# A change to a kernel

A Trainium2 kernel in Tile. Each change is traced through the code before it is run; then its result is given, and at the end why.

## The reference

~~~python
import numpy as np
import jax
import jax.numpy as jnp
def _softmax(x, axis=-1):
    return jax.nn.softmax(x, axis=axis)
def _gelu(x):
    return jax.nn.gelu(x, approximate=True)
def _silu(x):
    return jax.nn.silu(x)
def _sigmoid(x):
    return jax.nn.sigmoid(x)
def _layernorm(x, axis=-1, eps=1e-05):
    m = jnp.mean(x, axis=axis, keepdims=True)
    v = jnp.var(x, axis=axis, keepdims=True)
    return (x - m) / jnp.sqrt(v + eps)
def _scatter_add(tgt, idx, src, axis=0):
    return tgt.at[idx].add(src)
def _segment_sum(src, seg, n):
    return jax.ops.segment_sum(src, seg, n)
kernel_name = 'mk_adaln_d1_jaxref_r8_7e6d00'
def setup_inputs(seed: int=0):
    np.random.seed(seed)
    _w = jnp.asarray
    def _L0_attn_setup():
        import jax, jax.numpy as jnp
        import numpy as np
        B, S, D = (8, 256, 128)
        EPS = 1e-07
        def _loc_weights(steps):
            idx = jnp.arange(steps)
            location = jnp.abs(idx[None, :] - idx[:, None]).astype(jnp.float32)
            lw = 1.0 / (location + EPS) * (location != 0).astype(jnp.float32)
            return lw
        key = jax.random.key(seed)
        kx, kw = jax.random.split(key)
        x = jax.random.normal(kx, (B, S, D), dtype=jnp.float32)
        limit = float(np.sqrt(6.0 / (D + D)))
        W = jax.random.uniform(kw, (D, D), dtype=jnp.float32, minval=-limit, maxval=limit)
        b = jnp.zeros((D,), dtype=jnp.float32)
        return {'x': x, 'W': W, 'b': b}
    _L0_attn_in = _L0_attn_setup()
    def _L0_ffn_setup():
        import jax, jax.numpy as jnp
        import numpy as np
        D_MODEL, D_FF, N_EXPERTS, TOP_K = (128, 512, 8, 2)
        BATCH, SEQ = (2, 256)
        key = jax.random.key(seed)
        ks = jax.random.split(key, 10)
        s = 0.02
        return {'x': jax.random.normal(ks[0], (BATCH, SEQ, D_MODEL), jnp.float32), 'Wg': jax.random.normal(ks[1], (D_MODEL, N_EXPERTS), jnp.float32) * s, 'W1': jax.random.normal(ks[2], (N_EXPERTS, D_MODEL, D_FF), jnp.float32) * s, 'b1': jnp.zeros((N_EXPERTS, D_FF), jnp.float32), 'W2': jax.random.normal(ks[3], (N_EXPERTS, D_FF, D_MODEL), jnp.float32) * s, 'b2': jnp.zeros((N_EXPERTS, D_MODEL), jnp.float32), 'Ws1': jax.random.normal(ks[4], (D_MODEL, D_FF), jnp.float32) * s, 'bs1': jnp.zeros((D_FF,), jnp.float32), 'Ws2': jax.random.normal(ks[5], (D_FF, D_MODEL), jnp.float32) * s, 'bs2': jnp.zeros((D_MODEL,), jnp.float32)}
    _L0_ffn_in = _L0_ffn_setup()
    _L0_c = _w((lambda *s: np.random.randn(*s).astype(np.float32) * 0.05)(8, 128))
    _L0_wmod = _w((lambda *s: np.random.randn(*s).astype(np.float32) * 0.05)(128, 6 * 128) * 128 ** (-0.5))
    _d = {'L0_attn_x': _L0_attn_in['x'], 'L0_attn_W': _L0_attn_in['W'], 'L0_attn_b': _L0_attn_in['b'], 'L0_ffn_Wg': _L0_ffn_in['Wg'], 'L0_ffn_W1': _L0_ffn_in['W1'], 'L0_ffn_b1': _L0_ffn_in['b1'], 'L0_ffn_W2': _L0_ffn_in['W2'], 'L0_ffn_b2': _L0_ffn_in['b2'], 'L0_ffn_Ws1': _L0_ffn_in['Ws1'], 'L0_ffn_bs1': _L0_ffn_in['bs1'], 'L0_ffn_Ws2': _L0_ffn_in['Ws2'], 'L0_ffn_bs2': _L0_ffn_in['bs2'], 'L0_c': _L0_c, 'L0_wmod': _L0_wmod}
    _x0 = _d['L0_attn_x']
    _d['L0_attn_x'] = jax.random.normal(jax.random.fold_in(jax.random.key(seed), 1), (8, 1024, 128), dtype=_x0.dtype)
    del _x0
    return _d
def reference(L0_attn_x, L0_attn_W, L0_attn_b, L0_ffn_Wg, L0_ffn_W1, L0_ffn_b1, L0_ffn_W2, L0_ffn_b2, L0_ffn_Ws1, L0_ffn_bs1, L0_ffn_Ws2, L0_ffn_bs2, L0_c, L0_wmod):
    def _L0_attn_ref(x, W, b):
        import jax, jax.numpy as jnp
        import numpy as np
        B, S, D = (8, 256, 128)
        EPS = 1e-07
        def _loc_weights(steps):
            idx = jnp.arange(steps)
            location = jnp.abs(idx[None, :] - idx[:, None]).astype(jnp.float32)
            lw = 1.0 / (location + EPS) * (location != 0).astype(jnp.float32)
            return lw
        steps = x.shape[1]
        x_tran = jnp.matmul(x, W) + b
        weights = jnp.einsum('bsd,btd->bst', x_tran, x)
        lw = _loc_weights(steps)
        weights = jnp.exp(jnp.tanh(weights * lw))
        off_diag = 1.0 - jnp.eye(steps, dtype=weights.dtype)
        weights = weights * off_diag
        weights = weights / (jnp.sum(weights, axis=-1, keepdims=True) + EPS)
        return jnp.matmul(weights, x)
    def _L0_ffn_ref(x, Wg, W1, b1, W2, b2, Ws1, bs1, Ws2, bs2):
        import jax, jax.numpy as jnp
        import numpy as np
        D_MODEL, D_FF, N_EXPERTS, TOP_K = (128, 512, 8, 2)
        BATCH, SEQ = (2, 256)
        B, S, D = x.shape
        xf = x.reshape(B * S, D)
        T = B * S
        logits = xf @ Wg
        top_vals, top_idx = jax.lax.top_k(logits, TOP_K)
        top_w = jax.nn.softmax(top_vals, axis=-1)
        combine = jnp.zeros((T, N_EXPERTS), x.dtype).at[jnp.arange(T)[:, None], top_idx].add(top_w)
        h = jax.nn.relu(jnp.einsum('td,edf->tef', xf, W1) + b1)
        sparse = jnp.einsum('te,tef,efd->td', combine, h, W2)
        sparse = sparse + combine @ b2
        shared = jax.nn.relu(xf @ Ws1 + bs1) @ Ws2 + bs2
        out = sparse + shared
        return out.reshape(B, S, D)
    x = L0_attn_x
    mod = (_silu(L0_c) @ L0_wmod).reshape(L0_c.shape[0], 6, 1, -1)
    sa, ca, ga, sb, cb, gb = (mod[:, 0], mod[:, 1], mod[:, 2], mod[:, 3], mod[:, 4], mod[:, 5])
    ga = (2 * (ga >= 0) - 1) * jnp.maximum(jnp.abs(ga), 0.25)
    gb = (2 * (gb >= 0) - 1) * jnp.maximum(jnp.abs(gb), 0.25)
    h = _layernorm(x, axis=-1) * (1 + ca) + sa
    x = x + ga * _L0_attn_ref(h, L0_attn_W, L0_attn_b)
    h = _layernorm(x, axis=-1) * (1 + cb) + sb
    x = x + gb * _L0_ffn_ref(h, L0_ffn_Wg, L0_ffn_W1, L0_ffn_b1, L0_ffn_W2, L0_ffn_b2, L0_ffn_Ws1, L0_ffn_bs1, L0_ffn_Ws2, L0_ffn_bs2)
    return x
_drawn_inputs = setup_inputs
def setup_inputs(seed=0):
    import zlib
    import numpy as np
    out = dict(_drawn_inputs(seed))
    spreads = {'L0_attn_b': (0.0, 0.8),
     'L0_ffn_b1': (0.0, 0.8),
     'L0_ffn_b2': (0.0, 0.462),
     'L0_ffn_bs1': (0.0, 0.8),
     'L0_ffn_bs2': (0.0, 0.336)}
    factors = {'L0_attn_W': 8.0,
     'L0_ffn_Wg': 2.872,
     'L0_ffn_W1': 5.207,
     'L0_ffn_W2': 4.073,
     'L0_ffn_Ws1': 3.706,
     'L0_ffn_Ws2': 2.849}
    for name, (base, spread) in spreads.items():
        noise = np.random.default_rng([zlib.crc32(name.encode()), seed]).standard_normal(out[name].shape)
        drawn = base * np.exp(spread * noise) if base else spread * noise
        out[name] = jnp.asarray(drawn.astype(out[name].dtype))
    for name, factor in factors.items():
        out[name] = (out[name] * factor).astype(out[name].dtype)
    return out
~~~

## The kernel

This version passes the check below.

~~~python
from contextlib import ExitStack
import concourse.bass as bass
import concourse.tile as tile
from concourse import mybir
from concourse.masks import make_identity
from concourse._compat import with_exitstack
F32 = mybir.dt.float32
F32R = mybir.dt.float32r
BF16 = mybir.dt.bfloat16
I32 = mybir.dt.int32
AF = mybir.ActivationFunctionType
ALU = mybir.AluOpType
AX = mybir.AxisListType
PSUM = bass.MemoryType.PSUM
DRAM = bass.MemoryType.DRAM
LN_EPS = 1e-5
ATT_EPS = 1e-7
FLOOR = 0.25
LOWEST = -3.0e38
MAGIC = 0x5F3759DF
NOWHERE = 1 << 20
@with_exitstack
def kernel_body(
    ctx: ExitStack,
    tc: tile.TileContext,
    x: bass.AP,
    W: bass.AP,
    b_attn: bass.AP,
    Wg: bass.AP,
    W1: bass.AP,
    b1: bass.AP,
    W2: bass.AP,
    b2: bass.AP,
    Ws1: bass.AP,
    bs1: bass.AP,
    Ws2: bass.AP,
    bs2: bass.AP,
    c: bass.AP,
    wmod: bass.AP,
    out: bass.AP,
):
    nc = tc.nc
    B, S, D = x.shape
    E, _, DFF = W1.shape
    P = 128
    K = 2
    assert D == P
    NB = S // P
    H = 512
    NH = S // H
    HB = H // P
    FC = DFF // P
    G = 256
    GB = G // P
    NTOK = B * S
    CAP = NTOK + G
    NT = (NTOK * K + E * (G - 1)) // G
    R = D + 2
    NROW = E * CAP + G
    O_B1, O_W2 = 2 * DFF, 2 * DFF + FC
    O_B2 = O_W2 + FC * D
    WR = O_B2 + D
    PE, POOL = mybir.EngineType.PE, mybir.EngineType.Pool
    const = ctx.enter_context(tc.tile_pool(name="const", bufs=1))
    p1 = ctx.enter_context(tc.tile_pool(name="p1", bufs=1))
    p2 = ctx.enter_context(tc.tile_pool(name="p2", bufs=2))
    p3 = ctx.enter_context(tc.tile_pool(name="p3", bufs=3))
    p4 = ctx.enter_context(tc.tile_pool(name="p4", bufs=4))
    p8 = ctx.enter_context(tc.tile_pool(name="p8", bufs=8))
    small = ctx.enter_context(tc.tile_pool(name="small", bufs=2))
    dram = ctx.enter_context(tc.tile_pool(name="dram", bufs=1, space=DRAM))
    ps_mm = ctx.enter_context(tc.tile_pool(name="ps_mm", bufs=3, space=PSUM))
    ps_av = ctx.enter_context(tc.tile_pool(name="ps_av", bufs=3, space=PSUM))
    ps_tp = ctx.enter_context(tc.tile_pool(name="ps_tp", bufs=2, space=PSUM))
    def bank_mm(name: str):
        return ps_mm.tile([P, H], F32, tag="mm", name=name)
    def bank_av(name: str):
        return ps_av.tile([P, H], F32, tag="av", name=name)
    def bank_tp(name: str):
        return ps_tp.tile([P, H], F32, tag="tp", name=name)
    SOON = 400
    rows_d = dram.tile([NROW, R], F32, name="rows_d")
    res_d = dram.tile([NTOK * K, D], F32, name="res_d")
    wblk_d = dram.tile([E * P, WR], F32, name="wblk_d")
    mod_d = dram.tile([B, 6 * D], F32, name="mod_d")
    lw1_d = dram.tile([2 * S], F32, name="lw1_d")
    lwx_d = dram.tile([P * 2 * S], F32, name="lwx_d")
    wblk_v = wblk_d.rearrange("(e p) c -> e p c", p=P)
    NV = E * FC + FC + 1
    R_BS1, R_BA = E * FC, E * FC + FC
    x1s = [const.tile([P, NB, D], F32, name=f"x1_{b}") for b in range(B)]
    def load_x(b: int):
        nc.sync.dma_start(x1s[b], x[b].rearrange("(n p) d -> p n d", p=P))
    x_0 = x[0].rearrange("(n p) d -> p n d", p=P)
    nc.sync.dma_start(x1s[0][:, 0:HB, :], x_0[:, 0:HB, :])
    nc.sync.dma_start(x1s[0][:, HB:NB, :], x_0[:, HB:NB, :])
    crow = p4.tile([B, P], F32, tag="sh", name="crow")
    nc.scalar.dma_start(crow, c)
    wmod_sb = p4.tile([P, 6 * D], F32, tag="wt", name="wmod_sb")
    nc.scalar.dma_start(wmod_sb[:, 0 : 2 * D], wmod[:, 0 : 2 * D])
    W_sb = p4.tile([P, D], F32, tag="wt", name="W_sb")
    nc.sync.dma_start(W_sb, W)
    load_x(1)
    nc.sync.dma_start(wmod_sb[:, 2 * D : 6 * D], wmod[:, 2 * D : 6 * D])
    vrows = p4.tile([NV, P], F32, tag="wt", name="vrows")
    nc.sync.dma_start(vrows[R_BA:NV, :], b_attn.rearrange("(o p) -> o p", o=1))
    nc.sync.dma_start(vrows[0:R_BS1, :], b1.rearrange("e (f p) -> (e f) p", p=P))
    nc.sync.dma_start(vrows[R_BS1:R_BA, :], bs1.rearrange("(f p) -> f p", p=P))
    t_f = const.tile([P, 1], F32, name="t_f")
    nc.gpsimd.memset(t_f, 0.0)
    nc.scalar.activation(t_f, t_f, AF.Exp)
    LOFF = S - P
    LN = LOFF + S
    LW = 2 * S
    LC = LW // P
    off_i = p4.tile([P, LC], I32, tag="sh", name="off_i")
    nc.gpsimd.iota(off_i, pattern=[[1, LC]], base=-S, channel_multiplier=LC)
    ident = const.tile([P, P], F32, name="ident")
    make_identity(nc, ident)
    off = p4.tile([P, LC], F32, tag="sh", name="off")
    lw1 = p4.tile([P, LC], F32, tag="sh", name="lw1")
    with tc.high_priority():
        nc.vector.tensor_copy(off, off_i)
        nc.vector.scalar_tensor_tensor(off, off, -1.0, off, op0=ALU.mult, op1=ALU.max)
        nc.vector.tensor_scalar_add(lw1, off, ATT_EPS)
        nc.vector.reciprocal(lw1, lw1)
        lw_ready = nc.vector.scalar_tensor_tensor(
            lw1, off, 0.0, lw1, op0=ALU.not_equal, op1=ALU.mult
        )
    nc.scalar.dma_start(lw1_d.rearrange("(p c) -> p c", c=LC), lw1)
    nc.scalar.dma_start(
        lwx_d.rearrange("(p w) -> p w", w=LW), lw1_d.partition_broadcast(P)
    )
    lw = const.tile([P, LN], F32, name="lw")
    lw_read = nc.sync.dma_start(
        lw,
        lwx_d[P : P + P * (LW - 1)].rearrange("(p w) -> p w", w=LW - 1)[:, 0:LN],
    )
    offdiag = const.tile([P, P], F32, name="offdiag")
    nc.gpsimd.memset(offdiag, 1.0)
    nc.gpsimd.affine_select(
        out=offdiag,
        in_=offdiag,
        compare_op=ALU.not_equal,
        fill=0.0,
        base=0,
        pattern=[[-1, P]],
        channel_multiplier=1,
    )
    pc = bank_tp("pc")[:, :B]
    nc.tensor.transpose(pc, crow, ident[:B, :B])
    siluT = const.tile([P, B], F32, name="siluT")
    exp_c = nc.scalar.activation(siluT, pc, AF.Exp, scale=-1.0)
    mod0 = p4.tile([P, 2, D], F32, tag="sh", name="mod0")
    def first_modulation():
        nc.vector.tensor_scalar_add(siluT, siluT, 1.0)
        nc.vector.reciprocal(siluT, siluT)
        nc.vector.tensor_mul(siluT, siluT, pc)
        sbc = p4.tile([P, P], F32, tag="sh", name="sbc")
        nc.vector.tensor_copy(sbc, siluT[:, 0:1].to_broadcast([P, P]))
        pm0 = bank_tp("pm0")[:, : 2 * D]
        nc.tensor.matmul(pm0, sbc, wmod_sb[:, 0 : 2 * D], start=True, stop=True)
        mod0 = p4.tile([P, 2, D], F32, tag="sh", name="mod0")
        nc.vector.tensor_copy(mod0[:, 0, :], pm0[:, 0:D])
        nc.vector.tensor_scalar_add(mod0[:, 1, :], pm0[:, D : 2 * D], 1.0)
        mods[0] = mod0
    def floored(g, sgn):
        nc.vector.tensor_scalar(sgn, g, 0.0, 2.0, op0=ALU.is_ge, op1=ALU.mult)
        nc.vector.tensor_scalar_add(sgn, sgn, -1.0)
        nc.vector.scalar_tensor_tensor(g, g, -1.0, g, op0=ALU.mult, op1=ALU.max)
        nc.vector.scalar_tensor_tensor(g, g, FLOOR, sgn, op0=ALU.max, op1=ALU.mult)
    mods = {}
    def load_mod(b: int):
        t = p2.tile([P, 5, D], F32, tag="mod", name=f"mod_{b}")
        nc.sync.dma_start(
            t.rearrange("p j d -> p (j d)"), mod_d[b, 0 : 5 * D].partition_broadcast(P)
        )
        mods[b] = t
    gb = const.tile([P, B, D], F32, name="gb")
    cols = const.tile([P, NV], F32, name="cols")
    def vectors():
        pcol = bank_tp("pcol")
        nc.tensor.transpose(pcol[:, :NV], vrows, ident[:NV, :NV])
        nc.vector.tensor_copy(cols, pcol[:, :NV])
    def modulations():
        mrow = p3.tile([B, 6, D], F32, tag="hid", name="mrow")
        for j in range(2):
            pm = bank_tp(f"pm_{j}")
            nc.tensor.matmul(
                pm[:B, : 3 * D],
                siluT,
                wmod_sb[:, 3 * j * D : 3 * (j + 1) * D],
                start=True,
                stop=True,
            )
            nc.vector.tensor_copy(
                mrow[:, 3 * j : 3 * (j + 1), :].rearrange("b j d -> b (j d)"),
                pm[:B, : 3 * D],
            )
        msgn = p4.tile([B, D], F32, tag="sh", name="msgn")
        for j in (1, 4):
            nc.vector.tensor_scalar_add(mrow[:, j, :], mrow[:, j, :], 1.0)
        for j in (2, 5):
            floored(mrow[:, j, :], msgn)
        nc.sync.dma_start(mod_d, mrow.rearrange("b j d -> b (j d)"))
        nc.sync.dma_start(gb, mod_d[:, 5 * D : 6 * D].partition_broadcast(P))
    def soon():
        return tc.high_priority(offset=SOON)
    def split(hi, lo, src, eng=nc.vector):
        nc.scalar.copy(hi, src)
        eng.tensor_sub(lo, src, hi.bitcast(F32))
    W_hi = const.tile([P, D], F32R, name="W_hi")
    W_lo = const.tile([P, D], F32R, name="W_lo")
    with tc.issue_after(exp_c.ins):
        split(W_hi, W_lo, W_sb, nc.gpsimd)
    def normalize(dst, src, kind: str, name: str, nact: int = NB, then=None):
        st = small.tile([P, NB, nc.vector.BN_STATS_DIM], F32, tag=f"st{kind}", name=f"st_{name}")
        mv = small.tile([P, NB, nc.vector.BN_AGGR_DIM], F32, tag=f"mv{kind}", name=f"mv_{name}")
        for i in range(NB):
            nc.vector.bn_stats(st[:, i, :], src[:, i, :])
            nc.vector.bn_aggr(mv[:, i, :], st[:, i, :])
        if then:
            then()
        v = small.tile([P, NB], F32, tag=f"v{kind}", name=f"v_{name}")
        nc.vector.tensor_scalar_add(v, mv[:, :, 1], LN_EPS)
        y = small.tile([P, NB], F32, tag=f"y{kind}", name=f"y_{name}")
        a = small.tile([P, NB], F32, tag=f"a{kind}", name=f"a_{name}")
        yi, vi = y.bitcast(I32), v.bitcast(I32)
        nc.vector.tensor_scalar(yi, vi, 1, None, op0=ALU.arith_shift_right)
        nc.vector.tensor_scalar(yi, yi, -1, MAGIC, op0=ALU.mult, op1=ALU.add)
        for _ in range(3):
            nc.vector.tensor_mul(a, y, y)
            nc.vector.scalar_tensor_tensor(a, a, -0.5, v, op0=ALU.mult, op1=ALU.mult)
            nc.vector.scalar_tensor_tensor(y, a, 1.5, y, op0=ALU.add, op1=ALU.mult)
        nc.vector.scalar_tensor_tensor(
            a, mv[:, :, 0], -1.0, y, op0=ALU.mult, op1=ALU.mult
        )
        for i in range(nact, NB):
            nc.vector.tensor_scalar(
                dst[:, i, :],
                src[:, i, :],
                y[:, i : i + 1],
                a[:, i : i + 1],
                op0=ALU.mult,
                op1=ALU.add,
            )
        for i in range(nact):
            nc.scalar.activation(
                dst[:, i, :],
                src[:, i, :],
                AF.Identity,
                bias=a[:, i : i + 1],
                scale=y[:, i : i + 1],
            )
    def transposed(hi, lo, src, name: str):
        n = hi.shape[-1] // P
        for g in range(0, n, HB):
            m = min(HB, n - g)
            pt = bank_tp(f"pt_{name}_{g}")
            for i in range(m):
                nc.tensor.transpose(pt[:, i * P : (i + 1) * P], src(g + i), ident)
            part = slice(g * P, (g + m) * P)
            with soon():
                split(hi[:, part], lo[:, part], pt[:, : m * P])
    def product3(acc, a_hi, a_lo, b_hi, b_lo):
        nc.tensor.matmul(acc, a_hi, b_hi, start=True, stop=False)
        nc.tensor.matmul(acc, a_hi, b_lo, start=False, stop=False)
        nc.tensor.matmul(acc, a_lo, b_hi, start=False, stop=True)
    hs, hTs, qTs, pavs, wts, openers = {}, {}, {}, {}, {}, {}
    QB = 3
    def norm1(b: int, then=None):
        eng = nc.gpsimd if b else nc.vector
        h = p2.tile([P, NB, D + 1], F32, tag="h", name=f"h_{b}")
        hd = h[:, :, 0:D]
        nc.gpsimd.memset(h[:, :, D : D + 1], 1.0)
        normalize(hd, x1s[b], "a", f"a{b}", NB if b else HB, then)
        mod = mods[b]
        m = NB if b else HB
        for g in range(0, NB, m):
            hg = hd[:, g : g + m, :]
            eng.tensor_mul(hg, hg, mod[:, 1:2, :].to_broadcast([P, m, D]))
            a = eng.tensor_add(hg, hg, mod[:, 0:1, :].to_broadcast([P, m, D]))
        hs[b] = h
        return a.ins
    def turn_h(b: int):
        h = hs[b]
        hT = p1.tile([P, 2, S], F32R, tag="hT", name=f"hT_{b}")
        transposed(hT[:, 0, :], hT[:, 1, :], lambda i: h[:, i, 0:D], f"h{b}")
        hTs[b] = hT
    def queries(b: int):
        hT = hTs[b]
        qT = p1.tile([P, 2, S], F32R, tag="qT", name=f"qT_{b}")
        for g in range(NH):
            q = slice(g * H, (g + 1) * H)
            pq = bank_mm(f"pq_{b}_{g}")
            product3(pq, W_hi, W_lo, hT[:, 0, q], hT[:, 1, q])
            ba = cols[:, R_BA : R_BA + 1]
            with soon():
                nc.scalar.activation(qT[:, 0, q], pq, AF.Identity, bias=ba)
                nc.vector.scalar_tensor_tensor(
                    qT[:, 1, q],
                    pq,
                    ba,
                    qT[:, 0, q].bitcast(F32),
                    op0=ALU.add,
                    op1=ALU.subtract,
                )
        qTs[b] = qT
    def scores(b: int, n: int):
        hT, qT = hTs[b], qTs[b]
        wt = p4.tile([P, S], F32, tag="wt", name=f"wt_{b}_{n}")
        keys = slice(n * P, (n + 1) * P)
        for g in range(NH):
            q = slice(g * H, (g + 1) * H)
            psc = bank_mm(f"psc_{b}_{n}_{g}")
            product3(psc, hT[:, 0, keys], hT[:, 1, keys], qT[:, 0, q], qT[:, 1, q])
            l0 = g * H - n * P + LOFF
            with soon():
                nc.vector.tensor_mul(wt[:, q], psc, lw[:, l0 : l0 + H])
        with soon():
            nc.scalar.activation(wt, wt, AF.Tanh)
            nc.scalar.activation(wt, wt, AF.Exp)
            nc.vector.tensor_mul(wt[:, keys], wt[:, keys], offdiag)
        wts[b, n] = wt
    def attend(b: int, n: int):
        h, wt = hs[b], wts.pop((b, n))
        if n == 0:
            pavs[b] = [bank_av(f"pav_{b}_{i}") for i in range(0, NB, QB)]
        for i in range(NB):
            o = (i % QB) * (D + 1)
            opens = n == 0 and i % QB == 0
            with ExitStack() as after:
                if n == 0 and not opens:
                    after.enter_context(tc.issue_after(openers[b, i // QB]))
                mm = nc.tensor.matmul(
                    pavs[b][i // QB][:, o : o + D + 1],
                    wt[:, i * P : (i + 1) * P],
                    h[:, n, :],
                    start=opens,
                    stop=(n == NB - 1 and i in (QB - 1, 2 * QB - 1, NB - 1)),
                )
            if opens:
                openers[b, i // QB] = mm.ins
    def attended(b: int):
        mod, x1 = mods[b], x1s[b]
        for j, pa in enumerate(pavs.pop(b)):
            m = min(QB, NB - j * QB)
            pv = pa[:, : m * (D + 1)].rearrange("p (i d) -> p i d", d=D + 1)
            den = small.tile([P, QB], F32, tag="den", name=f"den_{b}_{j}")
            nc.vector.tensor_scalar_add(den[:, :m], pv[:, :, D], ATT_EPS)
            nc.vector.reciprocal(den[:, :m], den[:, :m])
            av = p4.tile([P, QB, D], F32, tag="sh", name=f"av_{b}_{j}")
            for i in range(m):
                nc.vector.scalar_tensor_tensor(
                    av[:, i, :],
                    pv[:, i, 0:D],
                    den[:, i : i + 1],
                    mod[:, 2, :],
                    op0=ALU.mult,
                    op1=ALU.mult,
                )
            xp = x1[:, j * QB : j * QB + m, :]
            nc.vector.tensor_add(xp, xp, av[:, :m, :])
    Wgx = const.tile([P, 2, E], F32R, name="Wgx")
    ws1 = const.tile([P, 2, DFF], F32R, name="ws1")
    ws2 = const.tile([P, FC, D], F32, name="ws2")
    rank = const.tile([P, NB, E], F32, name="rank")
    ecap = const.tile([P, NB, E], F32, name="ecap")
    before = const.tile([P, P], BF16, name="before")
    ones = const.tile([P, P], BF16, name="ones")
    cum = const.tile([P, 2, NB + 1, E], BF16, name="cum")
    bs2x = const.tile([2, G], F32R, name="bs2x")
    ones2 = const.tile([2, P], F32R, name="ones2")
    pad = const.tile([P, GB, R], F32, name="pad")
    first = const.tile([P, E], F32, name="first")
    wrow = const.tile([P, E], F32, name="wrow")
    upto = const.tile([P, E, E], F32, name="upto")
    def row_group(ins):
        tc.add_to_no_dep_group("rows", ins)
    def row_writer(ins):
        tc.declare_no_dep(ins, group="rows", reason="each writes rows of its own")
        row_group(ins)
    def iota_f32(dst, pattern, base, mult, name: str):
        t = p4.tile(list(dst.shape), I32, tag="sh", name=name)
        nc.gpsimd.iota(t, pattern=pattern, base=base, channel_multiplier=mult)
        nc.vector.tensor_copy(dst, t)
    def routing_constants():
        Wg_sb = p4.tile([P, E], F32, tag="sh", name="Wg_sb")
        nc.sync.dma_start(Wg_sb, Wg)
        split(Wgx[:, 0, :], Wgx[:, 1, :], Wg_sb)
        iota_f32(rank, [[0, NB], [-1, E]], E, 0, "rank_i")
        iota_f32(ecap, [[0, NB], [CAP, E]], 0, 0, "ecap_i")
        iota_f32(first, [[CAP, E]], -E * CAP, G, "first_i")
        iota_f32(wrow, [[P, E]], 0, 0, "wrow_i")
        iota_f32(t_f, [[0, 1]], 0, 1, "t_i")
        nc.gpsimd.memset(upto, 1.0)
        nc.gpsimd.affine_select(
            out=upto,
            in_=upto,
            compare_op=ALU.is_ge,
            fill=0.0,
            base=0,
            pattern=[[1, E], [-1, E]],
            channel_multiplier=0,
        )
        nc.gpsimd.memset(ones, 1.0)
        nc.gpsimd.affine_select(
            out=before,
            in_=ones,
            compare_op=ALU.is_gt,
            fill=0.0,
            base=0,
            pattern=[[1, P]],
            channel_multiplier=-1,
        )
        nc.gpsimd.memset(cum, 0.0)
        nc.gpsimd.memset(pad, 0.0)
        nc.gpsimd.memset(pad.bitcast(I32)[:, :, D : D + 1], NOWHERE)
        w = nc.sync.dma_start(
            rows_d[E * CAP : NROW, :].rearrange("(p n) d -> p n d", n=GB), pad
        )
        row_writer(w.ins)
    def mixture_constants():
        w1f = p4.tile([P, DFF], F32, tag="sh", name="ws1_f")
        nc.sync.dma_start(w1f, Ws1)
        split(ws1[:, 0, :], ws1[:, 1, :], w1f, nc.gpsimd)
        nc.sync.dma_start(ws2, Ws2.rearrange("(f p) d -> p f d", p=P))
        nc.gpsimd.memset(ones2.bitcast(F32), 1.0)
        bf = p4.tile([1, G], F32, tag="sh", name="bs2_f")
        for i in range(GB):
            nc.sync.dma_start(
                bf[:, i * D : (i + 1) * D], bs2.rearrange("(o d) -> o d", o=1)
            )
        blo = p4.tile([1, G], F32R, tag="sh", name="bs2_lo")
        split(bs2x[0:1, :], blo, bf)
        nc.sync.dma_start(bs2x[1:2, :].bitcast(F32), blo.bitcast(F32))
        nc.sync.dma_start(
            wblk_v[:, :, O_B1:O_W2].rearrange("e p f -> p e f"),
            cols[:, 0:R_BS1].rearrange("p (e f) -> p e f", f=FC),
        )
    def expert_constants(e: int):
        if True:
            nc.sync.dma_start(
                wblk_v[e, :, O_W2:O_B2].rearrange("p (f d) -> p f d", d=D),
                W2[e].rearrange("(f p) d -> p f d", p=P),
            )
            nc.sync.dma_start(wblk_v[e, :, O_B2:WR], b2[e].partition_broadcast(P))
            f = p4.tile([P, DFF], F32, tag="sh", name=f"w1f_{e}")
            nc.sync.dma_start(f, W1[e])
            s = p3.tile([P, 2, DFF], F32R, tag="hid", name=f"w1s_{e}")
            split(s[:, 0, :], s[:, 1, :], f, nc.gpsimd)
            nc.sync.dma_start(
                wblk_v[e, :, 0:O_B1], s.rearrange("p j f -> p (j f)").bitcast(F32)
            )
    def first_of_largest(v, name: str):
        m = small.tile([P, NB], F32, tag=f"m{name[0]}", name=f"m_{name}")
        nc.vector.tensor_reduce(m, v, AX.X, ALU.max)
        oh = small.tile([P, NB, E], F32, tag=f"oh{name[0]}", name=f"oh_{name}")
        nc.vector.tensor_tensor(
            oh, v, m.unsqueeze(2).to_broadcast([P, NB, E]), ALU.is_equal
        )
        nc.vector.tensor_mul(oh, oh, rank)
        r = small.tile([P, NB], F32, tag="r", name=f"r_{name}")
        nc.vector.tensor_reduce(r, oh, AX.X, ALU.max)
        nc.vector.tensor_tensor(
            oh, oh, r.unsqueeze(2).to_broadcast([P, NB, E]), ALU.is_equal
        )
        return m, oh
    h2Ts, sts, lgTs, picks, plis = {}, {}, {}, {}, {}
    def stage(b: int):
        st = p2.tile([P, NB, K, R], F32, tag="stage", name=f"stage_{b}")
        nc.gpsimd.iota(
            st.bitcast(I32)[:, :, :, D],
            pattern=[[K * P, NB], [1, K]],
            base=b * S * K,
            channel_multiplier=K,
        )
        sts[b] = st
    def norm2(b: int):
        mod, st = mods[b], sts[b]
        hd = st[:, :, 0, 0:D]
        normalize(hd, x1s[b], "f", f"f{b}")
        nc.vector.tensor_mul(hd, hd, mod[:, 4:5, :].to_broadcast([P, NB, D]))
        nc.vector.tensor_add(hd, hd, mod[:, 3:4, :].to_broadcast([P, NB, D]))
        nc.scalar.copy(st[:, :, 1, 0:D], hd)
    def turn_m(b: int):
        st = sts[b]
        h2T = p3.tile([P, 2, S], F32R, tag="big", name=f"h2T_{b}")
        transposed(h2T[:, 0, :], h2T[:, 1, :], lambda i: st[:, i, 0, 0:D], f"m{b}")
        h2Ts[b] = h2T
    def logits(b: int):
        h2T = h2Ts[b]
        lgTs[b] = []
        for g in range(NH):
            q = slice(g * H, (g + 1) * H)
            pgT = bank_tp(f"pgT_{b}_{g}")[: 2 * E, :]
            for j in range(2):
                nc.tensor.matmul(
                    pgT,
                    Wgx.rearrange("p j e -> p (j e)"),
                    h2T[:, j, q],
                    start=(j == 0),
                    stop=(j == 1),
                )
            lg = p4.tile([2 * E, H], F32, tag="sh", name=f"lgT_{b}_{g}")
            nc.scalar.copy(lg, pgT)
            lgTs[b].append(lg)
    def pick(b: int):
        lgT = lgTs.pop(b)
        plg = bank_tp(f"plg_{b}")[:, : NB * 2 * E].rearrange("p (n e) -> p n e", e=2 * E)
        for i in range(NB):
            nc.tensor.transpose(
                plg[:, i, :],
                lgT[i // HB][:, (i % HB) * P : (i % HB + 1) * P],
                ident[: 2 * E, : 2 * E],
            )
        lg = small.tile([P, NB, E], F32, tag="lg", name=f"lg_{b}")
        nc.scalar.copy(lg, plg[:, :, E : 2 * E])
        nc.vector.tensor_add(lg, plg[:, :, 0:E], lg)
        m1, oh1 = first_of_largest(lg, f"1_{b}")
        nc.vector.scalar_tensor_tensor(lg, oh1, LOWEST, lg, op0=ALU.mult, op1=ALU.add)
        m2, oh2 = first_of_largest(lg, f"2_{b}")
        ohs = small.tile([P, NB, E], BF16, tag="ohs", name=f"ohs_{b}")
        nc.vector.tensor_add(ohs, oh1, oh2)
        cm, nx = cum[:, b % 2], cum[:, (b + 1) % 2]
        for i in range(NB):
            nc.vector.tensor_add(cm[:, i + 1, :], cm[:, i, :], ohs[:, i, :])
        nc.vector.tensor_copy(nx[:, 0, :], cm[:, NB, :])
        st = sts[b]
        w1, w2 = st[:, :, 0, D + 1], st[:, :, 1, D + 1]
        nc.vector.tensor_sub(m2, m2, m1)
        nc.scalar.activation(m2, m2, AF.Exp)
        nc.vector.tensor_scalar_add(m1, m2, 1.0)
        nc.vector.reciprocal(w1, m1)
        nc.vector.tensor_mul(w2, m2, w1)
        picks[b] = oh1, oh2, ohs
    def place(b: int):
        oh1, oh2, ohs = picks.pop(b)
        cm = cum[:, b % 2]
        ppl = bank_tp(f"ppl_{b}")[:, : NB * E]
        nc.tensor.matmul(
            ppl, before, ohs.rearrange("p n e -> p (n e)"), start=True, stop=False
        )
        nc.tensor.matmul(
            ppl, ones, cm[:, 0:NB, :].rearrange("p n e -> p (n e)"), start=False, stop=True
        )
        pl = small.tile([P, NB, E], F32, tag="pl", name=f"pl_{b}")
        nc.vector.tensor_add(pl, ppl.rearrange("p (n e) -> p n e", e=E), ecap)
        plf = small.tile([P, NB, K], F32, tag="plf", name=f"plf_{b}")
        pk = small.tile([P, NB, E], F32, tag="pk", name=f"pk_{b}")
        for k, oh in enumerate((oh1, oh2)):
            nc.vector.tensor_mul(pk, pl, oh)
            nc.vector.tensor_reduce(plf[:, :, k], pk, AX.X, ALU.add)
        pli = small.tile([P, NB, K], I32, tag="pli", name=f"pli_{b}")
        nc.vector.tensor_copy(pli, plf)
        plis[b] = pli
    def scatter(b: int, blocks):
        st, pli = sts[b], plis[b]
        for i in blocks:
            for k in range(K):
                s = nc.gpsimd.indirect_dma_start(
                    out=rows_d,
                    out_offset=bass.IndirectOffsetOnAxis(ap=pli[:, i, k : k + 1], axis=0),
                    in_=st[:, i, k, :],
                    in_offset=None,
                    bounds_check=NROW - 1,
                    oob_is_err=False,
                )
                row_writer(s.ins)
                tc.add_to_no_dep_group(f"sent{b}", s.ins)
    def full_tiles(b: int):
        return max(0, -((E * (G - 1) - K * S * (b + 1)) // G))
    tabs, started = {}, {}
    known = []
    def expose():
        for t in range(len(tabs), len(known)):
            tabs[t] = known[t]
    def table(b: int, n: int):
        last = b == B - 1
        assert n <= P
        pn = bank_tp(f"pn_{b}")[:, :E]
        nc.tensor.matmul(pn, ones, cum[:, (b + 1) % 2, 0, :], start=True, stop=True)
        def vec(tag: str, dt=F32, w: int = E):
            return small.tile([P, w], dt, tag=f"t_{tag}", name=f"t_{tag}_{b}")
        cnt = vec("cnt")
        nc.vector.tensor_copy(cnt, pn)
        if last:
            ends = vec("ends", I32)
            nc.vector.tensor_add(ends, cnt, ecap[:, 0, :])
            for e in range(E):
                r = nc.sync.value_load(
                    ends[0:1, e : e + 1], min_val=e * CAP, max_val=e * CAP + NTOK
                )
                w = nc.sync.dma_start(
                    rows_d[bass.ds(r, G), :].rearrange("(p n) d -> p n d", n=GB), pad
                )
                row_writer(w.ins)
                tc.add_to_no_dep_group(f"sent{b}", w.ins)
        ni = vec("ni", I32)
        nc.vector.tensor_scalar_add(ni, cnt, float(G - 1 if last else 0))
        nc.vector.tensor_scalar(
            ni, ni, G.bit_length() - 1, None, op0=ALU.arith_shift_right
        )
        left = vec("left")
        nc.vector.tensor_copy(left, ni)
        done = started.get("done")
        if done is not None:
            nc.vector.tensor_sub(left, left, done)
        ee = small.tile([P, E, E], F32, tag="t_ee", name=f"t_ee_{b}")
        nc.vector.tensor_mul(ee, upto, left.unsqueeze(1).to_broadcast([P, E, E]))
        end = vec("end")
        nc.vector.tensor_reduce(end, ee, AX.X, ALU.add)
        beg = vec("beg")
        nc.vector.tensor_sub(beg, end, left)
        here, past = vec("here"), vec("past")
        nc.vector.tensor_scalar(here, beg, t_f, None, op0=ALU.is_le)
        nc.vector.tensor_scalar(past, end, t_f, None, op0=ALU.is_le)
        nc.vector.tensor_sub(here, here, past)
        row = vec("row")
        if done is None:
            nc.vector.tensor_scalar_mul(row, beg, -1.0)
        else:
            nc.vector.tensor_sub(row, done, beg)
        nc.vector.scalar_tensor_tensor(
            row, row, float(G), first, op0=ALU.mult, op1=ALU.add
        )
        nc.vector.tensor_mul(row, row, here)
        sel = vec("sel", F32, 2)
        nc.vector.tensor_reduce(sel[:, 0:1], row, AX.X, ALU.add)
        nc.vector.tensor_scalar_add(sel[:, 0:1], sel[:, 0:1], float(E * CAP))
        nc.vector.tensor_mul(here, here, wrow)
        nc.vector.tensor_reduce(sel[:, 1:2], here, AX.X, ALU.add)
        tt = vec("tt", I32, 2)
        nc.vector.tensor_copy(tt, sel)
        if not last:
            new = vec("new")
            nc.vector.tensor_scalar(new, beg, -1.0, float(n), op0=ALU.mult, op1=ALU.add)
            nc.vector.scalar_tensor_tensor(
                new, new, 0.0, left, op0=ALU.max, op1=ALU.min
            )
            if done is not None:
                nc.vector.tensor_add(new, new, done)
            started["done"] = new
        for i in range(n):
            known.append((tt, i, b))
    xrs, wbs, rhTs, hids = {}, {}, {}, {}
    XR = [(p8, "xr")] * 8
    WB = [(p3, "wb")] * 3
    MORE = [(p2, "h"), (p2, "mod")]
    XR_END = MORE + XR[:6] + MORE + XR[6:]
    WB_END = [(p1, "hT"), (p1, "qT")] + WB
    def buffer(t: int, usual, end, t_end: int):
        if t < t_end:
            return usual[0]
        return end[(t - t_end) % len(end)]
    def fetch_rows(t: int):
        tt, i, b = tabs[t]
        r = nc.sync.value_load(tt[i : i + 1, 0:1], min_val=0, max_val=E * CAP)
        pool, tag = buffer(t, XR, XR_END, T_XR)
        xr = pool.tile([P, GB, R], F32, tag=tag, name=f"xr_{t}")
        w = nc.sync.dma_start(
            xr, rows_d[bass.ds(r, G), :].rearrange("(p n) d -> p n d", n=GB)
        )
        row_group(w.ins)
        for later in range(b + 1, B):
            tc.declare_no_dep(
                w.ins, group=f"sent{later}", reason="all rows of this tile came before"
            )
        xrs[t] = xr
    def fetch_weights(t: int):
        tt, i, _ = tabs[t]
        r = nc.sync.value_load(tt[i : i + 1, 1:2], min_val=0, max_val=(E - 1) * P)
        pool, tag = buffer(t, WB, WB_END, T_WB)
        wb = pool.tile([P, WR], F32R, tag=tag, name=f"wb_{t}")
        nc.sync.dma_start(wb.bitcast(F32), wblk_d[bass.ds(r, P), :])
        wbs[t] = wb
    def turn(t: int):
        hT = p4.tile([P, 2, G], F32R, tag="rhT", name=f"rhT_{t}")
        xr = xrs[t]
        transposed(hT[:, 0, :], hT[:, 1, :], lambda i: xr[:, i, 0:D], f"r{t}")
        rhTs[t] = hT
    def up(name: str, w, hT_hi, hT_lo, bias):
        hid = p3.tile([P, FC, G], F32, tag="hid", name=f"hid_{name}")
        for f in range(0, FC, 2):
            pu = bank_mm(f"pu_{name}_{f}").rearrange("p (k g) -> p k g", k=2)
            for k in range(2):
                fs = slice((f + k) * P, (f + k + 1) * P)
                product3(pu[:, k, :], w[:, 0, fs], w[:, 1, fs], hT_hi, hT_lo)
            with soon():
                for k in range(2):
                    nc.scalar.activation(
                        hid[:, f + k, :], pu[:, k, :], AF.Relu, bias=bias(f + k)
                    )
        return hid
    def down(acc, hid, w, opened: bool):
        for i in range(GB):
            o = slice(i * P, (i + 1) * P)
            for f in range(FC):
                nc.tensor.matmul(
                    acc[:, o],
                    hid[:, f, o],
                    w[:, f, :],
                    start=(f == 0 and not opened),
                    stop=(f == FC - 1 and (i == GB - 1 or not opened)),
                )
    def up_routed(t: int):
        hT, wb = rhTs.pop(t), wbs[t]
        hids[t] = up(
            f"r{t}",
            wb[:, 0:O_B1].rearrange("p (j f) -> p j f", j=2),
            hT[:, 0, :],
            hT[:, 1, :],
            lambda f: wb.bitcast(F32)[:, O_B1 + f : O_B1 + f + 1],
        )
    def down_routed(t: int):
        xr, hid, wf = xrs.pop(t), hids.pop(t), wbs.pop(t).bitcast(F32)
        pd = bank_tp(f"pd_r{t}")[:, :G]
        down(pd, hid, wf[:, O_W2:O_B2].rearrange("p (f d) -> p f d", d=D), False)
        y = p3.tile([P, GB, D], F32, tag="ry", name=f"ry_{t}")
        nc.vector.tensor_add(
            y,
            pd.rearrange("p (i d) -> p i d", d=D),
            wf[:, O_B2:WR].unsqueeze(1).to_broadcast([P, GB, D]),
        )
        nc.vector.tensor_mul(
            y, y, xr[:, :, D + 1 : D + 2].to_broadcast([P, GB, D])
        )
        for i in range(GB):
            s = nc.gpsimd.indirect_dma_start(
                out=res_d,
                out_offset=bass.IndirectOffsetOnAxis(
                    ap=xr.bitcast(I32)[:, i, D : D + 1], axis=0
                ),
                in_=y[:, i, :],
                in_offset=None,
                bounds_check=NTOK * K - 1,
                oob_is_err=False,
            )
            tc.declare_no_dep(s.ins, group="res", reason="each writes rows of its own")
            tc.add_to_no_dep_group("res", s.ins)
    def up_shared(b: int, r: int):
        h2T = h2Ts[b]
        q = slice(r * G, (r + 1) * G)
        hids[b, r] = up(
            f"s{b}_{r}",
            ws1,
            h2T[:, 0, q],
            h2T[:, 1, q],
            lambda f: cols[:, R_BS1 + f : R_BS1 + f + 1],
        )
    def down_shared(b: int, r: int):
        pd = bank_tp(f"pd_s{b}_{r}")[:, :G]
        nc.tensor.matmul(pd, ones2, bs2x, start=True, stop=False)
        down(pd, hids.pop((b, r)), ws2, True)
        t = p3.tile([P, GB, D], F32, tag="ry", name=f"sh_{b}_{r}")
        nc.vector.tensor_mul(
            t,
            pd.rearrange("p (i d) -> p i d", d=D),
            gb[:, b : b + 1, :].to_broadcast([P, GB, D]),
        )
        xp = x1s[b][:, r * GB : (r + 1) * GB, :]
        nc.vector.tensor_add(xp, xp, t)
    units = []
    tiles = iter(range(NT))
    QS = S // G
    for b, n in enumerate((0, 6, 6, 6, 19 + 12)):
        units += [(b, r) for r in range(QS)] + [t for _, t in zip(range(n), tiles)]
    units += list(tiles) + [(b, r) for b in range(5, B) for r in range(QS)]
    at = {"rows": 0, "weights": 0, "turn": 0, "up": 0, "down": 0, "call": 0}
    called, lag = {}, [4]
    def ahead(what: str, upto: int, do, ready):
        while at[what] < min(upto, len(units)):
            u = units[at[what]]
            if isinstance(u, int):
                if not ready(u):
                    break
                do(u)
            at[what] += 1
    def fetch():
        i = at["up"]
        at["call"] += 1
        ahead("rows", i + 6, fetch_rows, lambda t: t in tabs)
        ahead("weights", i + 4, fetch_weights, lambda t: t in tabs)
        for t in xrs:
            called.setdefault(t, at["call"])
    def half_up():
        i = at["up"]
        fetch()
        ahead("turn", i + 3, turn, lambda t: t in xrs and called[t] + lag[0] <= at["call"])
        ahead("turn", i + 1, turn, lambda t: True)
        if i < len(units):
            u = units[i]
            up_routed(u) if isinstance(u, int) else up_shared(*u)
            at["up"] += 1
    def half_down():
        if at["down"] < at["up"] - (at["up"] < len(units)):
            u = units[at["down"]]
            down_routed(u) if isinstance(u, int) else down_shared(*u)
            at["down"] += 1
    def fill(n: int):
        for _ in range(n):
            half_up()
            half_down()
    def combine(b: int, g: int):
        x1 = x1s[b][:, g * HB : (g + 1) * HB, :]
        y = p4.tile([P, HB, K, D], F32, tag="wt", name=f"res_{b}_{g}")
        src = res_d[(b * S + g * H) * K : (b * S + (g + 1) * H) * K, :]
        nc.sync.dma_start(
            y.rearrange("p n k d -> p n (k d)"),
            src.rearrange("(n p k) d -> p n (k d)", p=P, k=K),
        )
        u = y[:, :, 0, :]
        nc.gpsimd.tensor_add(u, u, y[:, :, 1, :])
        nc.vector.tensor_mul(u, u, gb[:, b : b + 1, :].to_broadcast([P, HB, D]))
        nc.vector.tensor_add(u, u, x1)
        nc.sync.dma_start(
            out[b, g * H : (g + 1) * H, :].rearrange("(n p) d -> p n d", p=P), u
        )
    T_XR, T_WB = 37, 32
    lag[0] = 4
    EC = 10
    plan = {
        0: (0,) * 10,
        1: (0, 0, 0, 0, 0, 0, 0, 0, 1, 1),
        2: (0, 1, 0, 1, 0, 0, 1, 0, 1, 0),
        3: (1, 0, 0, 0, 0, 1, 1, 1, 1, 1),
        7: (1, 1, 1, 1, 1, 1, 1, 1, 1, 1),
    }
    route = {1: (5, 6, 7, 9), 3: (6, 7, 8, 9), B - 1: (3, 4, 5, 6)}
    sends = {1: (), 3: (), B - 1: ((6, 2), (7, 2), (8, 2), (9, 2))}
    with tc.manual_schedule(engines={PE, POOL}):
        with tc.high_priority(), tc.issue_after(lw_ready.ins):
            h_0 = norm1(0, first_modulation)
        ctx.enter_context(tc.issue_after(h_0))
        ctx.enter_context(tc.issue_after(lw_read.ins))
        vectors()
        turn_h(0)
        queries(0)
        modulations()
        load_mod(0)
        for b in range(B):
            if b + 1 < B:
                if b:
                    load_x(b + 1)
                load_mod(b + 1)
            steps = {}
            if b:
                at_m, at_l, at_p, at_c = route.get(b, (4, 5, 6, 8))
                steps = {at_m: turn_m, at_l: logits, at_p: pick, at_c: place}
            blocks = {}
            rest = NB
            for i, k in sends.get(b, ((8, 3), (9, 3))):
                blocks[i] = range(NB - rest, NB - rest + k)
                rest -= k
            for n in range(NB + 2):
                if n < NB:
                    scores(b, n)
                if n == NB and b + 1 < B:
                    turn_h(b + 1)
                if n == NB + 1 and b + 1 < B:
                    queries(b + 1)
                if n >= 2:
                    attend(b, n - 2)
                if b > 1 and n == 0:
                    scatter(b - 2, left)
                if n == 0 and b:
                    with soon() if b == 1 else ExitStack():
                        norm2(b - 1)
                if n == 0:
                    expose()
                if n == 3 and b + 1 < B:
                    norm1(b + 1)
                if n == 7:
                    stage(b)
                fetch()
                fill(plan.get(b, (1,) * 10)[n])
                if n in steps:
                    steps[n](b - 1)
                if b == 0 and n == 4:
                    routing_constants()
                if b == 0 and n == 8:
                    mixture_constants()
                k = NB + 2
                if 0 <= b * k + n - EC < E:
                    expert_constants(b * k + n - EC)
                if b > 1 and n == at_c:
                    table(b - 1, full_tiles(b - 1) - len(known))
                if b and n in blocks:
                    scatter(b - 1, blocks[n])
            left = range(NB - rest, NB)
            with soon() if b == 0 else ExitStack():
                attended(b)
        b = B - 1
        lag[0] = 2
        norm2(b)
        expose()
        fill(5)
        turn_m(b)
        half_up()
        logits(b)
        half_down()
        pick(b)
        fill(2)
        place(b)
        table(b, NT - len(known))
        for i in range(0, NB, 2):
            scatter(b, range(i, i + 2))
            fill(1)
        expose()
        while at["down"] < len(units):
            u = units[at["down"]]
            if u == (B - 3, 0):
                for b in range(B - 3):
                    for g in range(NH):
                        combine(b, g)
            fill(1)
            if not isinstance(u, int) and u[1] % 2 == 1:
                combine(u[0], u[1] // 2)
_INS = [
    "L0_attn_x",
    "L0_attn_W",
    "L0_attn_b",
    "L0_ffn_Wg",
    "L0_ffn_W1",
    "L0_ffn_b1",
    "L0_ffn_W2",
    "L0_ffn_b2",
    "L0_ffn_Ws1",
    "L0_ffn_bs1",
    "L0_ffn_Ws2",
    "L0_ffn_bs2",
    "L0_c",
    "L0_wmod",
]
_OUTS = [((8, 1024, 128), "float32")]
def kernel(**inputs):
    import numpy as _np
    import concourse.bacc as _bacc
    import concourse.tile as _tile
    from concourse import mybir as _mybir
    from concourse.bass_utils import run_bass_kernel_spmd as _run
    nc = _bacc.Bacc("TRN2", target_bir_lowering=False, num_devices=1)
    arrays, args = {}, []
    for name in _INS:
        a = _np.ascontiguousarray(inputs[name])
        arrays[f"in_{name}_dram"] = a
        args.append(nc.dram_tensor(f"in_{name}_dram", a.shape, _mybir.dt.from_np(a.dtype), kind="ExternalInput").ap())
    for i, (shape, dtype) in enumerate(_OUTS):
        dt = _mybir.dt.from_np(_np.dtype(dtype))
        args.append(nc.dram_tensor(f"out_{i}_dram", shape, dt, kind="ExternalOutput").ap())
    with _tile.TileContext(nc) as tc:
        kernel_body(tc, *args)
    r = _run(nc, [arrays], core_ids=[0])
    got = tuple(r.results[0][f"out_{i}_dram"] for i in range(len(_OUTS)))
    return got[0]
~~~

## The check

Each version is built for the chip and then run in the instruction-level simulator with its race detector on. The run must end, and the outputs must be finite and agree with the reference within bounds. A version can fail by a data race, a semaphore race, a deadlock, NaN or inf, wrong values, a read of memory that it has not written, or a refusal by the build. The simulator fills memory that was never written with NaN and refuses most reads of bytes that still belong to an earlier tile. Tile gives a tile its slot at its first write; tiles of one tag take their slots in the order in which the code first writes them, while other ready work may be reordered; a deadlock over slots is found when the kernel is built.

## Change 1, to the kernel above

~~~diff
--- before.py
+++ after.py
@@ -60,6 +60,7 @@
     O_B1, O_W2 = 2 * DFF, 2 * DFF + FC
     O_B2 = O_W2 + FC * D
     WR = O_B2 + D
+    from collections import deque
     PE, POOL = mybir.EngineType.PE, mybir.EngineType.Pool
     const = ctx.enter_context(tc.tile_pool(name="const", bufs=1))
     p1 = ctx.enter_context(tc.tile_pool(name="p1", bufs=1))
@@ -753,11 +754,12 @@
         nc.tensor.matmul(pd, ones2, bs2x, start=True, stop=False)
         down(pd, hids.pop((b, r)), ws2, True)
         t = p3.tile([P, GB, D], F32, tag="ry", name=f"sh_{b}_{r}")
-        nc.vector.tensor_mul(
-            t,
-            pd.rearrange("p (i d) -> p i d", d=D),
-            gb[:, b : b + 1, :].to_broadcast([P, GB, D]),
-        )
+        with soon():
+            nc.vector.tensor_mul(
+                t,
+                pd.rearrange("p (i d) -> p i d", d=D),
+                gb[:, b : b + 1, :].to_broadcast([P, GB, D]),
+            )
         xp = x1s[b][:, r * GB : (r + 1) * GB, :]
         nc.vector.tensor_add(xp, xp, t)
     units = []
@@ -801,21 +803,29 @@
         for _ in range(n):
             half_up()
             half_down()
-    def combine(b: int, g: int):
-        x1 = x1s[b][:, g * HB : (g + 1) * HB, :]
-        y = p4.tile([P, HB, K, D], F32, tag="wt", name=f"res_{b}_{g}")
-        src = res_d[(b * S + g * H) * K : (b * S + (g + 1) * H) * K, :]
+    RES = [(p4, "wt")] * 4 + [(p2, "stage")] * 2 + [(p3, "wb")] * 3
+    taken = []
+    def results(b: int, i: int, n: int):
+        pool, tag = RES[len(taken) % len(RES)]
+        taken.append(b)
+        y = pool.tile([P, n, K, D], F32, tag=tag, name=f"res_{b}_{i}")
+        t0 = b * S + i * P
         nc.sync.dma_start(
             y.rearrange("p n k d -> p n (k d)"),
-            src.rearrange("(n p k) d -> p n (k d)", p=P, k=K),
+            res_d[t0 * K : (t0 + n * P) * K, :].rearrange(
+                "(n p k) d -> p n (k d)", p=P, k=K
+            ),
         )
         u = y[:, :, 0, :]
         nc.gpsimd.tensor_add(u, u, y[:, :, 1, :])
-        nc.vector.tensor_mul(u, u, gb[:, b : b + 1, :].to_broadcast([P, HB, D]))
-        nc.vector.tensor_add(u, u, x1)
+        nc.vector.tensor_mul(u, u, gb[:, b : b + 1, :].to_broadcast([P, n, D]))
+        return u
+    def store(b: int, i: int, n: int, u):
+        nc.vector.tensor_add(u, u, x1s[b][:, i : i + n, :])
         nc.sync.dma_start(
-            out[b, g * H : (g + 1) * H, :].rearrange("(n p) d -> p n d", p=P), u
-        )
+            out[b, i * P : (i + n) * P, :].rearrange("(n p) d -> p n d", p=P), u
+        )
+    AHEAD, EACH = 6, 1
     T_XR, T_WB = 37, 32
     lag[0] = 4
     EC = 10
@@ -907,15 +917,25 @@
             scatter(b, range(i, i + 2))
             fill(1)
         expose()
+        parts = [(b, i, HB) for b in range(B - 1) for i in range(0, NB, HB)]
+        parts += [(B - 1, i, GB) for i in range(0, NB, GB)]
+        parts = deque(parts)
+        ready = deque()
         while at["down"] < len(units):
             u = units[at["down"]]
-            if u == (B - 3, 0):
-                for b in range(B - 3):
-                    for g in range(NH):
-                        combine(b, g)
+            tail = not isinstance(u, int)
+            if tail:
+                for _ in range(AHEAD if u[:2] == (B - 3, 0) else EACH):
+                    if parts:
+                        p = parts.popleft()
+                        ready.append((*p, results(*p)))
             fill(1)
-            if not isinstance(u, int) and u[1] % 2 == 1:
-                combine(u[0], u[1] // 2)
+            if tail:
+                while ready and (ready[0][0], ready[0][1] + ready[0][2]) <= (
+                    u[0],
+                    (u[1] + 1) * GB,
+                ):
+                    store(*ready.popleft())
 _INS = [
     "L0_attn_x",
     "L0_attn_W",
~~~

### Trace

1. The diff, hunk by hunk.
   - A local import of `deque`; no buffer is touched.
   - In `down_shared`, the `tensor_mul` of `pd` (a `tp` bank) into `t` (tag `ry`) goes under `soon()`.
   - `combine` is split into `results` (load from `res_d`, Pool add, multiply by `gb`) and `store` (add `x1s`, DMA to `out`). The tile comes from `RES`, a ring of nine: four `wt`, two `stage`, three `wb`. `AHEAD, EACH = 6, 1` is new.
   - The final loop takes pieces from `parts`, moves them to `ready`, and stores those whose `x1s` rows are finished.

2. Does the raised priority upset anything? The `tensor_mul` reads `pd` after the last matmul of `down` and writes `t`. The `tensor_add` into `xp` reads `t`, so it follows by dependency. First writes of `ry` keep their code order, as the check's text says of one tag. This VectorE instruction has one PSUM input, `pd`, with `gb` in SBUF, which is within the one-PSUM-input limit that the Trainium skill gives in its PSUM page. This place closes.

3. Do the new tiles fit their slots? A part of `n = HB = 4` takes 4·2·128·4 = 4096 bytes per partition, and `n = GB = 2` takes 2048. A `wt` slot already holds S·4 = 4096, a `stage` slot 8·2·130·4 = 8320, and a `wb` slot 1668·4 = 6672. No slot grows.

4. Where does the final loop begin? `half_up` adds one to `at["up"]` each time, and `half_down` keeps `down` at `up - 1`. Fills in the main loop: b=0 gives 0, b=1 gives 2, b=2 gives 4, b=3 gives 6, b=4 to 6 give 30 by the default, b=7 gives 10, in all 52. Then come `fill(5)`, one half pair, `fill(2)` and four `fill(1)`: 12 more. So `up = 64` and `down = 63`.

5. What are the units? `NT = (16384 + 8·255) // 256 = 71`, and `QS = 4`.
   - Indices 0–3 are shared b=0; 4–7 shared b=1; 8–13 tiles; 14–17 shared b=2; 18–23 tiles; 24–27 shared b=3; 28–33 tiles; 34–37 shared b=4.
   - Indices 38–68 are tiles 18–48, and 69–90 are tiles 49–70.
   - Indices 91–102 are shared b=5, 6 and 7, twelve units; the total is 103.
   The loop begins at index 63, a routed tile. Every shared unit with b ≤ 4 is already behind it.

6. Can the ring deadlock over slots? The first `results` call comes at `u == (5, 0)`, with `down = 91` and `up = 92`. All routed tiles to index 90 have been through `down_routed`, so every `wb` tile and its last reader precede in PE order. `stage_6` and `stage_7` are released by scatters written earlier on Pool, whose order is fixed by `manual_schedule`, and by earlier turns. The last `wt` readers are the `attend` matmuls of b=7. Six pieces take ring places 0–5, and the tenth piece (place 0 again) waits for the store of the first, which is written earlier. No cycle is found.

7. Could a load of `res_d` pass the scatters that fill it? Only the scatters carry `declare_no_dep(... group="res")`; the load in `results` does not, so Tile orders it after them. All scatters are traced before index 91. The Trainium skill's DMA page says a DMA reading another's bytes must wait for the completion semaphore, which Tile emits for such a dependency. This closes.

8. Does a store read `x1s` rows before the shared add? The test is `(b, i + n) <= (u[0], (u[1] + 1) * GB)`, after `fill(1)` has downed `u`, since `down` advances one per pass. For `(7, 2)` the limit is (7, 6); part `(7, 2, 2)` compares (7, 4) and is allowed after units (7,0) and (7,1). Rows are complete whenever the test passes.

9. Are all parts taken? `parts` has 7·2 = 14 pieces of four blocks for b=0..6, plus `range(0, 8, 2)` = 4 pieces for b=7: 18. Takings: the line `for _ in range(AHEAD if u[:2] == (B - 3, 0) else EACH)` runs only when `tail` holds, which is twelve passes.
   - First pass, (5,0): 6 pieces, (0,0) to (2,4).
   - (5,1): (3,0). (5,2): (3,4). (5,3): (4,0).
   - (6,0): (4,4). (6,1): (5,0). (6,2): (5,4). (6,3): (6,0).
   - (7,0): (6,4). (7,1): (7,0). (7,2): (7,2). (7,3): (7,4).
   The sum is 6 + 11 = 17. The eighteenth piece, `(7, 6, 2)`, stays in `parts`.

10. Is there a later flush? The `while at["down"] < len(units)` loop ends with `down = 103`, and `_INS` follows. No line after it drains `parts` or `ready`. Was that row range written before the change? The old loop called `combine(7, 1)` at unit (7,3), covering rows 512–1023 of batch 7; that call is removed. Therefore `out[7, 768:1024, :]` has no writer anywhere. All seventeen taken pieces are stored: at (7,3) the limit is (7, 8) and `(7, 4, 2)` compares (7, 6).

11. Weighing. Space, slot order, dependencies and engine legality show no fault. The missing piece is certain on every schedule: 256 rows of the output are never stored. Nothing in the kernel reads them, so no refused read is expected on the device side. The simulator fills unwritten memory with NaN, and the finite test on the output should meet it. Were the output buffer zeroed instead, it would be wrong values; the stated fill makes NaN the forecast.

Verdict before the run: it produces NaN or inf (chance of passing: 3 in 100).

### Result

The version produced NaN or inf.

~~~text
output 0 (8, 1024, 128): relative error nan (under 2e-2 is asked for); farthest at (7, 768, 0): nan for 1.412215232849121; 32768 of 1048576 elements are not finite
~~~

## Trying a fix

Step 9 finds it: 6 + 11 takings against 18 pieces leave `(7, 6, 2)` in `parts`. The message agrees: its farthest element is (7, 768, 0), row 6·128, and its 32768 non-finite elements are 256 rows of 128. The repair must supply one more taking; `AHEAD` sets the count.

~~~diff
--- before.py
+++ after.py
@@ -826,5 +826,5 @@
             out[b, i * P : (i + n) * P, :].rearrange("(n p) d -> p n d", p=P), u
         )
-    AHEAD, EACH = 6, 1
+    AHEAD, EACH = 7, 1
     T_XR, T_WB = 37, 32
     lag[0] = 4
~~~

With 7 + 11 = 18 takings, `(7, 6, 2)` is taken at unit (7, 3) and its end (7, 8) meets the limit (7, 8), so it is stored. A pass takes at most seven pieces and every piece is stored in the pass that takes it, so the ring of nine never waits on a store written later. The seventh piece now takes its `wb` slot one pass earlier, but all routed tiles are already behind unit (5, 0). An unseen fault elsewhere remains a small risk. Chance of passing: 93 in 100.

The patched version passed the check.

The run confirms the count: 7 + 11 takings serve all 18 pieces, and every output row agrees with the reference; the patched version was not run on a chip. The patch cures the fault, adds no ordering and gives up no part of the change. It still rests on the takings of the twelve passes adding up to at least the number of pieces. A loop after the `while` that takes and stores what is left in `parts` would remove that dependence.

## Why change 1 failed

The rule comes from the code: every output row needs a store, and a queue from which so many pieces are taken per pass needs at least as many takings as pieces, or a line that drains the rest. Before the change each range was named by its own call, so no count of takings had to reach a count of pieces: the last odd shared unit called `combine(7, 1)`. A chip would be harmed too, since the failing program holds no store for those rows; what it would return there was not run.

The trace in hindsight. The forecast of NaN was right. Step 9 decided it, and step 10 followed the lost piece to `out[7, 768:1024, :]`. Recounted, the 52 + 12 fills, the 71 tiles, the 103 units, the tail at indices 91 to 102 and the slot sizes 4096, 8320 and 6672 all hold. One clause of step 6 is false: the last reader of a `wb` tile is not in PE order, since in `down_routed` the VectorE `tensor_add` reads `wf[:, O_B2:WR]` after the matmuls. That reader is still written before the first `results` call, so the step's conclusion stands. Step 11 left open whether an unwritten output shows as NaN or as finite wrong values; the message settles it as NaN. The patched version builds and runs with the same ring of slots, which supports step 6 on deadlock.

To carry over. When a loop that did one fixed batch of work is turned into a queue fed at so many pieces per pass, count the pieces against the passes on which the feeding condition holds, and look for a line that drains the rest.
